# A change to a kernel

A Trainium2 kernel in Tile. Each change is traced through the code before it is run; then its result is given, and at the end why.

## The inputs

From the reference program:

~~~python
kernel_name = 'mk_conv_preact_d4_conv_nchw64_d9e0af'
~~~

The reference program's inputs, by name, type and shape:

~~~text
x: float32 [16, 64, 128, 128]
L0_conv_conv_w: float32 [64, 64]
L2_conv_W: float32 [64, 64, 3, 3]
L2_conv_b: float32 [64]
L3_conv_w_bin: float32 [64, 64, 3, 3]
L3_conv_w1x1: float32 [64, 64, 1, 1]
L3_conv_b1x1: float32 [64]
L3_conv_gamma: float32 [64]
L3_conv_beta: float32 [64]
~~~

## The kernel

This version passes the check below.

~~~python
from collections import deque
from contextlib import ExitStack
import numpy as np
import concourse.bass as bass
import concourse.tile as tile
from concourse import mybir
from concourse._compat import with_exitstack
F32 = mybir.dt.float32
AF = mybir.ActivationFunctionType
ALU = mybir.AluOpType
AX = mybir.AxisListType
B, C, H, W = 16, 64, 128, 128
P = 128
HW = H * W
HH = H // 2
NP = H // 2
R = 8
NS = HH // R
EARLY = 3
CP = 4
GN_EPS = 1e-5
BN_EPS = 1e-5
TO_SLOTS = [(0, 0, 1, 0), (0, 1, 0, 0), (0, 1, 1, 1), (1, 0, 0, 1), (1, 0, 1, 2), (1, 1, 0, 2)]
TO_PAIRS = [(0, 0, 0, 1), (0, 0, 1, 0), (0, 1, 0, 0), (1, 0, 1, 2), (1, 1, 0, 2), (1, 1, 1, 1)]
PLANE = NP * W
def single(table, n):
    for o in range(2):
        planes = [i for m, i, half, _ in table if (m, half) == (n, o)]
        if len(planes) == 1:
            return o, planes[0]
NAMES = [("I", P), ("same", P), ("hsame", P), ("gavg", P), ("gmean", P), ("bnavg", P), ("Id", C), ("q", 1),
         ("keep0", 1), ("keep1", 1), ("left", 1), ("right", 1), ("I3", 3 * P), ("lower", 1), ("upper", 1)]
AT = {}
K_END = 0
for _n, _w in NAMES:
    AT[_n] = (K_END, K_END + _w)
    K_END += _w
class InOrder:
    def __init__(self, tc, engine):
        self.tc, self.engine = tc, engine
    def __getattr__(self, name):
        call = getattr(self.engine, name)
        def ordered(*args, **kwargs):
            return self.tc.keep_in_program_order(call(*args, **kwargs))
        return ordered
def constants():
    k = np.zeros((P, K_END), np.float32)
    p = np.arange(P)
    ch = p % C
    def put(name, a):
        k[:, AT[name][0]:AT[name][1]] = a
    same = ch[:, None] == ch[None, :]
    pair = ch[:, None] // 2 == ch[None, :] // 2
    put("I", np.eye(P))
    put("same", same)
    put("hsame", 0.5 * same)
    put("gavg", 0.25 * pair)
    put("gmean", pair / (2.0 * HW))
    put("bnavg", (ch[:, None] == (p // 2)[None, :]) / (B * HW))
    put("Id", ch[:, None] == np.arange(C)[None, :])
    put("q", 0.25)
    put("keep0", (~((ch >= C // 4) & (ch < C // 2)))[:, None])
    put("keep1", (~(ch < C // 4))[:, None])
    left, right = ch < C // 4, (ch >= C // 4) & (ch < C // 2)
    put("left", left[:, None])
    put("right", right[:, None])
    put("I3", np.concatenate([np.eye(P) * m[:, None] for m in (left, ~left & ~right, right)], axis=1))
    put("lower", (p < C)[:, None])
    put("upper", (p >= C)[:, None])
    return k
@with_exitstack
def tile_kernel(ctx: ExitStack, tc: tile.TileContext, x, cw_h, w2_t, b2, wbin_t, w1_t, b1, gamma, beta, consts, out):
    nc = tc.nc
    pe, dve, act, sp, pool = (InOrder(tc, e) for e in (nc.tensor, nc.vector, nc.scalar, nc.sync, nc.gpsimd))
    PSUM = bass.MemoryType.PSUM
    cpool = ctx.enter_context(tc.tile_pool(name="cpool", bufs=1))
    dram = ctx.enter_context(tc.tile_pool(name="dram", bufs=1, space=bass.MemoryType.DRAM))
    small = ctx.enter_context(tc.tile_pool(name="small", bufs=4))
    kc = cpool.tile([P, K_END], F32, name="kc")
    def k(name):
        return kc[:, AT[name][0]:AT[name][1]]
    def const(shape, name):
        return cpool.tile(shape, F32, name=name)
    cwh = const([P, C], "cwh")
    b2_sb, b1_sb, gamma_sb, beta_sb = (const([P, 1], n) for n in ("b2_sb", "b1_sb", "gamma_sb", "beta_sb"))
    bn_sum = cpool.tile([P, B * NS], F32, name="bn_sum")
    bn_sq = cpool.tile([P, B * NS], F32, name="bn_sq")
    x2_d = [dram.tile([W + (2 * C + 1) * PLANE], F32, name=f"x2_d{b}") for b in range(B)]
    x3_d = [dram.tile([C * HW], F32, name=f"x3_d{b}") for b in range(B)]
    y_d = [dram.tile([C * HW], F32, name=f"y_d{b}") for b in range(B)]
    def flat(ap):
        return ap.rearrange("p j w -> p (j w)")
    def halves(d, h, r0, n):
        v = d[0:C * HW].rearrange("(c r) -> c r", r=HW)
        return v[:, (h * HH + r0) * W:(h * HH + r0 + n) * W]
    def pairs(d, s):
        return d.rearrange("(c j s w) -> c j s w", j=NP, s=2, w=W)[:, :, s, :]
    def planes(d, shift=0):
        return d[W + shift:W + shift + 2 * C * PLANE].rearrange("(p j w) -> p j w", j=NP, w=W)
    wpool = ctx.enter_context(tc.tile_pool(name="wpool", bufs=1))
    xin = ctx.enter_context(tc.tile_pool(name="xin", bufs=2))
    work = ctx.enter_context(tc.tile_pool(name="work", bufs=2))
    ring = ctx.enter_context(tc.tile_pool(name="ring", bufs=2))
    stp = ctx.enter_context(tc.tile_pool(name="stp", bufs=2))
    ps_two = ctx.enter_context(tc.tile_pool(name="ps_two", bufs=2, space=PSUM))
    ps_one = ctx.enter_context(tc.tile_pool(name="ps_one", bufs=1, space=PSUM))
    ps_po = ctx.enter_context(tc.tile_pool(name="ps_po", bufs=1, space=PSUM))
    ps_g = ctx.enter_context(tc.tile_pool(name="ps_g", bufs=1, space=PSUM))
    ps_sm = ctx.enter_context(tc.tile_pool(name="ps_sm", bufs=1, space=PSUM))
    def sv(name, n=1):
        return small.tile([P, n], F32, tag=name, name=name)
    def cols(o):
        return slice(o * C, (o + 1) * C)
    last = [1]
    def small_product(dst, wt, src):
        for o in (1 - last[0], last[0]):
            pe.matmul(dst[cols(o)], wt[:, cols(o)], src, start=True, stop=True)
        last[0] = o
    bank = ps_sm.tile([P, 512], F32, name="bank")
    turn = [0]
    def sm(n, rows=P):
        if n > 8:
            return bank[0:rows, P:P + n]
        turn[0] = (turn[0] + 1) % 16
        return bank[0:rows, 8 * turn[0]:8 * turn[0] + n]
    xw = wpool.tile([P, W // 2, C + 1, 2], F32, name="xw")
    pool.memset(xw[:, :, C, :], 1.0)
    wb = work.tile([P, R + 1, W + 2], F32, tag="u", name="wb")
    wb = flat(wb)[0:C, 0:9 * C].rearrange("p (y x c) -> p y x c", y=3, x=3)
    w1 = work.tile([P, R, W + 2], F32, tag="e", name="w1", bufs=1)[0:C, 0, 0:C]
    sp.dma_start(kc[:, 0:P], consts[:, 0:P])
    pool.dma_start(kc[:, P:K_END], consts[:, P:K_END])
    for t, src in ((wb, wbin_t), (w1, w1_t), (cwh, cw_h)):
        pool.dma_start(t, src)
    junk = wpool.tile([P, R * W], mybir.dt.bfloat16, name="junk")
    wbd = wpool.tile([P, P], F32, name="wbd")
    pool.memset(wbd, 0.0)
    w2 = wpool.tile([P, 3, 3, P], F32, name="w2")
    w3 = wpool.tile([P, 3, 3, P], F32, name="w3")
    pool.memset(w3, 0.0)
    xh = wpool.tile([P, 3, R + 2, W + 2], F32, name="xh")
    pool.memset(xh, 0.0)
    pool.memset(w2, 0.0)
    for t, src in ((b2_sb, b2), (b1_sb, b1), (gamma_sb, gamma), (beta_sb, beta)):
        pool.dma_start(t, src)
    for slot, i, o, ky in TO_SLOTS:
        pool.dma_start(w2[i * C:(i + 1) * C, slot, :, o * C:(o + 1) * C], w2_t[:, ky])
    w0 = wpool.tile([P, P], F32, name="w0")
    pool.memset(w0, 0.0)
    diffs, twins = {}, {}
    for name in ("d2", "d3"):
        diffs[name] = wpool.tile([P, 2, CP, W + 2], F32, name=name)
        pool.memset(diffs[name], 0.0)
        twins[name] = wpool.tile([P, 2, CP, W + 2], F32, name=f"q{name}")
        pool.memset(twins[name], 0.0)
    def weights_of_layer_3():
        for ky in range(3):
            pw = sm(3 * C, rows=C).rearrange("p (k c) -> p k c", k=3)
            for kx in range(3):
                pe.matmul(pw[:, kx, :], wb[:, ky, kx, :], w1, start=True, stop=True)
            for slot, i, o, kk in TO_PAIRS:
                if kk == ky:
                    dve.tensor_copy(w3[i * C:(i + 1) * C, slot, :, o * C:(o + 1) * C], pw)
    wm = wpool.tile([P, 3, P], F32, name="wm")
    packed = {}
    def other_weights():
        for n in range(2):
            o = 1 - single(TO_SLOTS, n)[0]
            dve.tensor_copy(wm[:, :, cols(o)], w2[:, n, :, cols(o)])
        for name, w, table in (("pk2", w2, TO_SLOTS), ("pk3", w3, TO_PAIRS)):
            dve.tensor_add(w[:, 2], w[:, 0], w[:, 1])
            packed[name] = wpool.tile([P, 2, C], F32, name=name)
            for n in range(2):
                o, i = single(table, n)
                for kx, half in ((1, i), (0, 1 - i)):
                    dve.tensor_copy(
                        packed[name][half * C:(half + 1) * C, n], w[i * C:(i + 1) * C, n, kx, o * C:(o + 1) * C]
                    )
    chains = []
    def tick():
        for c in list(chains):
            if next(c, chains) is chains:
                chains.remove(c)
    def rstd(mE, eps):
        me = sv("me", 2)
        dve.tensor_copy(me, mE)
        nv = sv("nv")
        dve.scalar_tensor_tensor(nv, me[:, 0:1], me[:, 0:1], me[:, 1:2], op0=ALU.mult, op1=ALU.subtract)
        var = sv("var")
        dve.tensor_scalar(var, nv, -1.0, eps, op0=ALU.mult, op1=ALU.add)
        sd = sv("sd")
        act.activation(sd, var, AF.Sqrt)
        yield
        r0 = sv("r0")
        dve.reciprocal(r0, sd)
        e = sv("e")
        dve.scalar_tensor_tensor(e, var, r0, r0, op0=ALU.mult, op1=ALU.mult)
        dve.tensor_scalar(e, e, -0.5, 1.5, op0=ALU.mult, op1=ALU.add)
        r = sv("r")
        dve.tensor_mul(r, r0, e)
        return r, me[:, 0:1]
    def coefficients(st, put, back=None):
        s2 = sv("s2", 2)
        dve.tensor_reduce(s2, st, axis=AX.X, op=ALU.add)
        yield
        pm = sm(2)
        small_product(pm, k("gmean"), s2)
        yield
        r, mean = yield from rstd(pm, GN_EPS)
        co = sv("co", 2) if back is None else sv("co2", 6)
        dve.tensor_copy(co[:, 0:1], r)
        dve.scalar_tensor_tensor(co[:, 1:2], mean, -1.0, r, op0=ALU.mult, op1=ALU.mult)
        if back is not None:
            dve.reciprocal(co[:, 2:3], r)
            dve.tensor_mul(co[:, 3:4], co[:, 2:3], k("left"))
            dve.tensor_mul(co[:, 4:5], co[:, 2:3], k("right"))
            dve.tensor_add(co[:, 5:6], mean, back)
        put(co)
    lead = {}
    def gram_chain(b, pg):
        gs = stp.tile([P, C + 1], F32, tag="gs", name=f"gs_{b}", bufs=1)
        dve.tensor_copy(gs, pg)
        if b > 1:
            yield
        gd = sm(C + 1)
        small_product(gd, k("same"), gs)
        yield
        g = stp.tile([P, C + 1], F32, tag="g", name=f"g_{b}", bufs=1)
        dve.tensor_scalar_mul(g, gd, 1.0 / HW)
        mu = g[:, C:C + 1]
        st = sv("st0", 2)
        dve.tensor_copy(st[:, 0:1], mu)
        junk0 = stp.tile([P, C], F32, tag="junk0", name=f"junk0_{b}", bufs=1)
        dve.scalar_tensor_tensor(
            junk0, g[:, 0:C], 1.0, k("Id"), op0=ALU.mult, op1=ALU.mult, accum_out=st[:, 1:2]
        )
        if b > 1:
            yield
        pm = sm(2)
        small_product(pm, k("gavg"), st)
        yield
        r, mean = yield from rstd(pm, GN_EPS)
        vv = sv("vv", 5)
        dve.tensor_scalar_mul(vv[:, 0:1], mu, -1.0)
        dve.tensor_sub(vv[:, 1:2], mu, mean)
        dve.tensor_copy(vv[:, 2:3], mu)
        dve.tensor_sub(vv[:, 3:4], mu, mean)
        dve.tensor_scalar_mul(vv[:, 4:5], mean, -1.0)
        if b > 1:
            yield
        pr = sm(2 * P, rows=2)
        pe.matmul(pr[:, 0:P], vv[:, 0:2], k("hsame"), start=True, stop=True)
        pe.matmul(pr[:, P:2 * P], vv[:, 2:4], k("hsame"), start=True, stop=True)
        yield
        rw = stp.tile([2, 2 * P], F32, tag="rw", name=f"rw_{b}", bufs=1)
        dve.tensor_copy(rw, pr)
        if b > 1:
            yield
        pc = sm(C)
        pe.matmul(pc, rw[:, 0:P], rw[:, P:P + C], start=True, stop=True)
        yield
        cs = stp.tile([P, 2, C], F32, tag="cs", name=f"cs_{b}", bufs=1)
        for s in range(2):
            dve.tensor_add(cs[:, s, :], pc, g[:, 0:C])
        rc = stp.tile([P, C], F32, tag="rc", name=f"rc_{b}", bufs=1)
        dve.tensor_scalar(rc, cwh, r, 0.5, op0=ALU.mult, op1=ALU.mult)
        csf = cs.rearrange("p s c -> p (s c)")
        if b > 1:
            yield
        pq = sm(C)
        small_product(pq, csf, rc)
        yield
        r2 = sv("r2")
        dve.tensor_mul(r2, r, r)
        for s in range(2):
            rows = slice(s * C, (s + 1) * C)
            dve.tensor_scalar_mul(wbd[rows, rows], pq[rows], r2[rows])
        ad = stp.tile([P, C], F32, tag="ad", name=f"ad_{b}", bufs=1)
        dve.scalar_tensor_tensor(ad, pq, r2, k("Id"), op0=ALU.mult, op1=ALU.add)
        abd = stp.tile([P, P], F32, tag="abd", name=f"abd_{b}", bufs=EARLY + 3)
        dve.tensor_add(abd, wbd, k("I"))
        if b > 1:
            yield
        pd = sm(C + 3)
        small_product(pd[:, 0:C], csf, ad)
        small_product(pd[:, C:C + 2], abd, vv[:, 2:4])
        small_product(pd[:, C + 2:C + 3], wbd, vv[:, 4:5])
        yield
        pp = stp.tile([P, 2, C], F32, tag="pp", name=f"pp_{b}", bufs=1)
        for s in range(2):
            dve.tensor_mul(pp[:, s, :], pd[:, 0:C], ad)
        av = sv("av", 3)
        dve.tensor_copy(av, pd[:, C:C + 3])
        if b > 1:
            yield
        pk = sm(1)
        small_product(pk, pp.rearrange("p s c -> p (s c)"), k("q"))
        if b > 1:
            yield
        bias = sv("bias")
        dve.tensor_copy(bias, av[:, 2:3])
        st1 = sv("st1", 2)
        dve.tensor_add(st1[:, 0:1], av[:, 0:1], bias)
        t = sv("t1")
        dve.scalar_tensor_tensor(t, av[:, 1:2], av[:, 1:2], pk, op0=ALU.mult, op1=ALU.subtract)
        dve.scalar_tensor_tensor(
            st1[:, 1:2], st1[:, 0:1], st1[:, 0:1], t, op0=ALU.mult, op1=ALU.subtract
        )
        if b > 1:
            yield
        pm = sm(2)
        small_product(pm, k("gavg"), st1)
        yield
        r, mean = yield from rstd(pm, GN_EPS)
        co = stp.tile([P, 4], F32, tag="co1", name=f"co1_{b}", bufs=EARLY + 3)
        dve.tensor_copy(co[:, 0:1], r)
        dve.tensor_sub(co[:, 1:2], bias, mean)
        dve.tensor_mul(co[:, 1:2], co[:, 1:2], r)
        dve.reciprocal(co[:, 2:3], r)
        dve.tensor_copy(co[:, 3:4], mean)
        lead[b] = abd, co
    def gram_product(pg, w):
        s = w % 2
        pe.matmul(
            pg[s * C:(s + 1) * C, :], xw[:, w // 2, 0:C, s], xw[:, w // 2, :, s],
            start=(w < 2), stop=(w >= W - 2),
        )
        last[0] = s
    def rows_to_columns(b, m, t):
        act.copy(
            xw[:, :, m * C // 8:(m + 1) * C // 8, :].rearrange("p w c t -> p c w t"),
            t.rearrange("p c (w t) -> p c w t", t=2),
        )
    def first_gram():
        pg = ps_g.tile([P, CP, W], F32, tag="g", name="pg_0")[:, 0, 0:C + 1]
        src = []
        t = sv("sd")
        dve.memset(t, 1.0)
        act.activation(t, t, AF.Sqrt)
        for m in range(NS):
            t = ring.tile([P, 2, CP, W], F32, tag="x3", name=f"x_first_{m}", bufs=NS + 2)
            t = t.rearrange("p a j w -> p (a j w)")
            for h in range(2):
                sp.dma_start(t[h * C:(h + 1) * C], halves(x[0].rearrange("c h w -> (c h w)"), h, m * R, R))
            src.append(t)
        for m in range(NS + 1):
            if m < NS:
                two = ps_two.tile([P, 2, CP, W], F32, tag="two", name=f"turned_{m}").rearrange("p a j w -> p (a j) w")
                for j in range(R):
                    pe.transpose(two[:, j], src[m][:, j * P:(j + 1) * P], k("I"))
                for h, copy in ((0, dve.tensor_copy), (1, act.copy)):
                    copy(xw[:, m * R:(m + 1) * R, 0:C, h], two[:, :, h * C:(h + 1) * C])
            if m > 0:
                for w in range(2 * R * (m - 1), 2 * R * m):
                    gram_product(pg, w)
        run(Front, 0, Front.first, 0)
        rows = []
        for m in range(NS):
            t = ring.tile([P, C // 8, W], F32, tag="x3", name=f"xr_1_{m}", bufs=NS + 2)
            sp.dma_start(t, x[1].rearrange("c h w -> h c w")[:, m * C // 8:(m + 1) * C // 8, :])
            rows.append(t)
        for link, _ in enumerate(gram_chain(0, pg)):
            if link in (2, 3, 4, 5, 6, 7):
                rows_to_columns(1, link - 2, rows[link - 2])
        for m in range(6, NS):
            rows_to_columns(1, m, rows[m])
    class Gram:
        first, last = 0, NS + 1
        def __init__(self, b):
            self.b, self.xr, self.w = b, {}, 0
        def at(self, i, q):
            b = self.b
            CG = C // 8
            if i < NS:
                if q == 0 and i != 1:
                    for m in range(i + (1 if i == 2 else 2) if i else 0, min(i + 3, NS)):
                        t = xin.tile([P, CG, W], F32, tag="xr", name=f"xr_{b}_{m}", bufs=3)
                        sp.dma_start(t, x[b].rearrange("c h w -> h c w")[:, m * CG:(m + 1) * CG, :])
                        self.xr[m] = t
                if q == 3 and i > 0:
                    for m in (0, 1) if i == 1 else (i,):
                        rows_to_columns(b, m, self.xr.pop(m))
                return
            n = 4 * (i - NS) + q
            if n == 0:
                self.pg = ps_g.tile([P, CP, W], F32, tag="g", name=f"pg_{b}")[:, 0, 0:C + 1]
            for _ in range(22 if n < 4 else 20 if n < 6 else 0):
                gram_product(self.pg, self.w)
                self.w += 1
            if n == 6:
                chains.append(gram_chain(b, self.pg))
    lo, hi = slice(0, C), slice(C, P)
    coefs2, coefs3 = {}, {}
    class Front:
        first, last = -3, NS
        def __init__(self, b):
            self.b, self.xs, self.po, self.x2 = b, {}, {}, {}
            self.st = stp.tile([P, 2, NS], F32, tag="st2", name=f"st2_{b}")
        def chunk(self, i):
            return xh[:, (self.b * NS + i) % 3]
        def normalized(self, dst, src, rows=slice(0, P)):
            act.activation(dst, src, AF.Identity, bias=self.co[rows, 1:2], scale=self.co[rows, 0:1])
        def load(self, i):
            b = self.b
            t = xin.tile([P, R, W], F32, tag="x", name=f"x_{b}_{i}")
            for h in range(2):
                sp.dma_start(flat(t[h * C:(h + 1) * C]), halves(x[b].rearrange("c h w -> (c h w)"), h, i * R, R))
            self.xs[i] = t
        def mix(self, i, g):
            if self.b == i == 0:
                if g == 0:
                    self.two = ps_two.tile([P, 2, CP, W], F32, tag="two", name="po_0_0")
                po = self.two[:, g]
            else:
                po = ps_po.tile([P, CP, W], F32, tag="po", name=f"po_{self.b}_{i}_{g}")
            small_product(po, self.abd, self.xs[i][:, g * CP:(g + 1) * CP, :])
            self.po[i, g] = po
        def prepare(self, i, g):
            po = self.po[i, g]
            self.normalized(self.chunk(i)[:, 1 + g * CP:1 + (g + 1) * CP, 1:1 + W], po)
            if g == 0 and i > 0:
                self.normalized(self.chunk(i - 1)[:, R + 1, 1:1 + W], po[:, 0, :])
            if g == 1 and i + 1 < NS:
                self.normalized(self.chunk(i + 1)[:, 0, 1:1 + W], po[:, CP - 1, :])
        def at(self, i, q):
            b = self.b
            if q == 0:
                if i == -3:
                    self.xe = xin.tile([P, W], F32, tag="xe", name=f"xe_{b}", bufs=1)
                    sp.dma_start(self.xe[lo], x[b][:, HH, :])
                    sp.dma_start(self.xe[hi], x[b][:, HH - 1, :])
                    sp.dma_start(x2_d[b][0:W].rearrange("(p w) -> p w", p=1), w0[0:1, 0:W])
                if i + 3 < NS:
                    self.load(i + 3)
                if -1 <= i < NS - 1:
                    self.prepare(i + 1, 1)
                if 1 <= i:
                    self.store(i - 1)
                    act.activation(
                        junk.rearrange("p (j w) -> p j w", w=W), self.x2.pop(i - 1), AF.Square,
                        accum_out=self.st[:, 1, i - 1:i],
                    )
                if i == NS:
                    chains.append(coefficients(self.st, lambda co: coefs2.update({b: co}), b2_sb))
            if q == 1 and -2 <= i < NS - 2:
                if i == -2:
                    self.abd, self.co = lead.pop(b)
                    self.pe = ps_g.tile([P, CP, W], F32, tag="g", name=f"pe_{b}")[:, 0, :]
                    small_product(self.pe, self.abd, self.xe)
                self.mix(i + 2, 0)
            if q == 2:
                if i == -2:
                    nc.gpsimd.memset(self.chunk(0)[lo, 0, :], 0.0)
                    self.normalized(self.chunk(0)[hi, 0, 1:1 + W], self.pe[hi], hi)
                    self.pel = small.tile([P, W], F32, tag="pel", name=f"pel_{b}", bufs=1)
                    self.normalized(self.pel[lo], self.pe[lo], lo)
                if i == NS - 2:
                    nc.gpsimd.memset(self.chunk(NS - 1)[hi, R + 1, :], 0.0)
                    act.copy(self.chunk(NS - 1)[lo, R + 1, 1:1 + W], self.pel[lo])
            if 0 <= i < NS:
                self.sobel(i, q)
            if q == 2 and -2 <= i < NS - 2:
                self.prepare(i + 2, 0)
            if q == 3 and -2 <= i < NS - 2:
                self.mix(i + 2, 1)
                self.xs.pop(i + 2)
        def sobel(self, i, q):
            b = self.b
            v = self.chunk(i)
            if q == "first of 0":
                self.u = work.tile([P, R + 1, W + 2], F32, tag="u", name=f"u_{b}_{i}")
                self.e = work.tile([P, R, W + 2], F32, tag="e", name=f"e_{b}_{i}", bufs=1)
                dve.scalar_tensor_tensor(
                    self.u, v[:, 1:R + 2, :], 3.0, v[:, 0:R + 1, :], op0=ALU.mult, op1=ALU.add
                )
                dve.tensor_sub(self.e, v[:, 2:R + 2, :], v[:, 0:R, :])
            h, p = self.u[:, 0:R, :], self.e[:, :, 0:W + 1]
            gx, gy = h[:, :, 0:W], p[:, :, 0:W]
            if q == 1:
                dve.scalar_tensor_tensor(h, h, 3.0, self.u[:, 1:R + 1, :], op0=ALU.mult, op1=ALU.add)
                dve.scalar_tensor_tensor(p, self.e[:, :, 1:W + 2], 3.0, p, op0=ALU.mult, op1=ALU.add)
                dve.tensor_sub(gx, h[:, :, 2:W + 2], gx)
                dve.scalar_tensor_tensor(gy, gy, 3.0, p[:, :, 1:W + 1], op0=ALU.mult, op1=ALU.add)
            if q == "first of 2":
                act.activation(gx, gx, AF.Abs)
                act.activation(gy, gy, AF.Abs)
            if q == 2:
                dve.scalar_tensor_tensor(
                    gx, v[:, 1:1 + R, 1:1 + W], self.co[:, 2:3], gx, op0=ALU.mult, op1=ALU.add
                )
            if q == 3:
                dve.scalar_tensor_tensor(
                    gx, gy, self.co[:, 3:4], gx, op0=ALU.add, op1=ALU.add, accum_out=self.st[:, 0, i:i + 1]
                )
                self.x2[i] = gx
        def store(self, i):
            d = planes(x2_d[self.b]).rearrange("(c s) j w -> c s j w", s=2)
            for h in range(2):
                for s in range(2):
                    j0 = (h * HH + i * R) // 2
                    sp.dma_start(
                        d[:, s, j0:j0 + R // 2, :],
                        self.x2[i][h * C:(h + 1) * C].rearrange("p (j s) w -> p s j w", s=2)[:, s],
                    )
    def by_parity(t):
        v = t[:, 0:R, :].rearrange("p (j s) w -> p s j w", s=2)
        return v[:, 0], v[:, 1]
    def difference(name, n, t, m=CP):
        even, odd = by_parity(t)
        after = t[:, 1:R + 1, :].rearrange("p (j s) w -> p s j w", s=2)[:, 1]
        dve.tensor_sub(diffs[name][:, n, 0:m, 1:1 + W], (after if n else even)[:, 0:m], odd[:, 0:m])
    def taps(o, p, wts, srcs, pad=0):
        made = []
        for kx in (1, 0, 2):
            o0, o1 = (0, W) if kx == 1 else (1, W) if kx == 0 else (0, W - 1)
            for wt, src in zip(wts, srcs):
                made.append((
                    p[cols(o), :, o0:o1], wt[:, kx, cols(o)], src[:, :, o0 + kx - 1 + pad:o1 + kx - 1 + pad]
                ))
        return made
    def issue(halves):
        n = [0, 0]
        while n[0] < len(halves[0]) or n[1] < len(halves[1]):
            o = 1 - last[0]
            if n[o] == len(halves[o]):
                o = last[0]
            dst, wt, src = halves[o][n[o]]
            n[o] += 1
            pe.matmul(dst, wt, src, start=(n[o] == 1), stop=(n[o] == len(halves[o])))
            last[0] = o
    def products(p, wts, srcs):
        issue([taps(o, p, wts, srcs) for o in range(2)])
    def shared(p, wt, t, m=CP):
        products(p[:, 0:m], [wt], [by_parity(t)[1][:, 0:m]])
    def own(p, n, table, wt, name, m=CP, both=None):
        d, q, pk = diffs[name][:, n, 0:m], twins[name][:, n, 0:m], packed[f"pk{name[1]}"][:, n]
        o, _ = single(table, n)
        some = [None, None]
        some[1 - o] = taps(1 - o, p[:, 0:m], [wt[:, n] if both is None else both], [d], 1)
        some[o] = [
            (p[cols(o), 0:m], pk, q[:, :, 1:1 + W]),
            (p[cols(o), 0:m, 0:W - 1], wt[:, n, 2, cols(o)], d[:, :, 2:1 + W]),
        ]
        issue(some)
    tiles3 = {}
    class Layer2:
        first, last = -2, NS
        def __init__(self, b):
            self.b, self.v, self.whole, self.edges, self.p = b, {}, {}, {}, {}
            self.st = stp.tile([P, 2, NS], F32, tag="st3", name=f"st3_{b}")
            tiles3[b] = []
        def load(self, i):
            b = self.b
            N = (R + 1) * W + 2
            t = ring.tile([P, N], F32, tag="v2", name=f"v2_{b}_{i}", bufs=3)
            for c0, c1, shift in ((0, C // 4, 1), (C // 4, C // 2, -1), (C // 2, C, 0)):
                cut = R * W + 1 - shift
                parts = [(0, i * R, N)] if i + 1 < NS else [(0, i * R, cut), (cut, -R, N)]
                for at, j, end in parts:
                    for s in range(2):
                        first = j * W + at - 1 + shift
                        src = x2_d[b][W + first:W + first + 2 * C * PLANE].rearrange("(c s n) -> s c n", s=2, n=PLANE)
                        sp.dma_start(t[s * C + c0:s * C + c1, at:end], src[s, c0:c1, 0:end - at])
            self.v[i] = t[:, 1:N - 1].rearrange("p (j w) -> p j w", w=W)
            self.whole[i] = t
        def store(self, i):
            d, t = x3_d[self.b], tiles3[self.b][i]
            for s in range(2):
                v = pairs(d, 1)[:, i * R:(i + 1) * R, :].rearrange("c (n s) w -> c s n w", s=2)
                sp.dma_start(v[:, s], t[hi, s])
            for s in range(2):
                j = i * R + 1 + s
                m = CP if i + 1 < NS or s == 0 else CP - 1
                if j + 2 * m <= NP:
                    v = pairs(d, 0)[:, j:j + 2 * m, :].rearrange("c (n s) w -> c s n w", s=2)[:, 0]
                else:
                    v = pairs(d, 0)[:, j - 1:j - 1 + 2 * m, :].rearrange("c (n s) w -> c s n w", s=2)[:, 1]
                sp.dma_start(v, t[lo, s, 0:m])
            if i + 1 == NS:
                sp.dma_start(pairs(d, 0)[:, 0:1, :], t[lo, 1, CP - 1:CP])
        def twin(self, n):
            d, q = diffs["d2"], twins["d2"]
            _, i = single(TO_SLOTS, n)
            pool.dma_start(flat(q[cols(i), n]), flat(d[cols(i), n]))
            pool.dma_start(
                flat(q[cols(1 - i), n])[:, 1:CP * (W + 2)], flat(d[cols(i), n])[:, 0:CP * (W + 2) - 1]
            )
        def square(self, i):
            act.activation(
                junk, tiles3[self.b][i].rearrange("p s j w -> p (s j w)"), AF.Square,
                accum_out=self.st[:, 1, i:i + 1],
            )
        def at(self, i, q):
            b = self.b
            closing = i + 1 == NS
            m = CP - 1 if closing else CP
            if q == 0:
                if 1 <= i:
                    two = self.p.pop(i - 1)[0]
                    e = self.edges.pop(i - 1).rearrange("p t (m n) -> p t n m", n=2)
                    for side, w in ((0, 0), (1, W - 1)):
                        dve.tensor_add(two[:, :, :, w], two[:, :, :, w], e[:, side])
                    x3 = ring.tile([P, 2, CP, W], F32, tag="x3", name=f"x3_{b}_{i - 1}", bufs=NS + 2)
                    tiles3[b].append(x3)
                    dve.scalar_tensor_tensor(
                        x3.rearrange("p s j w -> p s (j w)"), two.rearrange("p s j w -> p s (j w)"), 1.0,
                        self.c.unsqueeze(1).to_broadcast([P, 2, CP * W]),
                        op0=ALU.mult, op1=ALU.add, accum_out=self.st[:, 0, i - 1:i],
                    )
                if 0 <= i < NS:
                    difference("d2", 0, self.v[i], m)
                    self.twin(0)
            if q == 1:
                if i == 0:
                    self.wi = stp.tile([P, 2, 3, P], F32, tag="wi", name=f"wi_{b}", bufs=1)
                    for n, base in ((0, w2[:, 2]), (1, wm)):
                        dve.scalar_tensor_tensor(
                            self.wi[:, n].rearrange("p k o -> p (k o)"), k("I3"), self.co[:, 2:3],
                            base.rearrange("p k o -> p (k o)"), op0=ALU.mult, op1=ALU.add,
                        )
                if -1 <= i < NS - 1:
                    if i == -1:
                        self.co = coefs2.pop(b)
                    t, f = self.v[i + 1], self.whole.pop(i + 1)
                    act.activation(f, f, AF.Identity, bias=self.co[:, 1:2], scale=self.co[:, 0:1])
                    e = stp.tile([P, 2, R], F32, tag="edges", name=f"edges_{b}_{i + 1}", bufs=3)
                    for side, at in ((0, 0), (1, W + 1)):
                        for rows, j in ((lo, 1), (hi, 0)):
                            n = at + j * W
                            pool.tensor_scalar_mul(
                                e[rows, side], f[rows, n:n + (R - 1) * W + 1:W], self.co[rows, 3 + side:4 + side]
                            )
                    self.edges[i + 1] = e
                    pool.tensor_scalar_mul(t[:, :, 0], t[:, :, 0], k("keep0"))
                    pool.tensor_scalar_mul(t[:, :, W - 1], t[:, :, W - 1], k("keep1"))
                if i + 2 < NS:
                    self.load(i + 2)
                if i == NS:
                    self.square(i - 1)
                    chains.append(coefficients(self.st, lambda co: coefs3.update({b: co})))
            if q == 2:
                if 0 <= i < NS:
                    t = self.v[i]
                    one = ps_one.tile([P, CP, W], F32, tag="one", name=f"one2_{b}_{i}")
                    two = ps_two.tile([P, 2, CP, W], F32, tag="two", name=f"two2_{b}_{i}")
                    self.p[i] = two, one
                    shared(one, self.wi[:, 0], t, m)
                    if closing:
                        small_product(one[:, m, :], w0, t[:, R, :])
                    both = self.wi[:, 1]
                    own(two[:, 1], 1, TO_SLOTS, w2, "d2", m, both)
                    if closing:
                        p = two[:, 1, m:CP]
                        issue([taps(0, p, [both], [t[:, R:R + 1, :]]), taps(1, p, [both], [t[:, R - 1:R, :]])])
                if 1 <= i < NS:
                    self.square(i - 1)
                if 1 <= i:
                    self.store(i - 1)
            if q == 3:
                if 0 <= i < NS:
                    t = self.v.pop(i)
                    two, one = self.p[i]
                    both = self.wi[:, 1]
                    own(two[:, 0], 0, TO_SLOTS, w2, "d2", m, both)
                    if closing:
                        p, srcs = two[:, 0, m:CP], [t[:, R - 2:R - 1, :], t[:, R - 1:R, :]]
                        issue([taps(0, p, [w2[:, 0], both], srcs), taps(1, p, [both, w2[:, 1]], srcs)])
            if q == "first of 3" and 0 <= i < NS:
                self.c = ring.tile([P, CP * W], F32, tag="c2", name=f"c2_{b}_{i}", bufs=1)
                act.activation(self.c, flat(self.p[i][1]), AF.Identity, bias=self.co[:, 5:6])
            if q == "last of 3" and -1 <= i < NS - 1:
                difference("d2", 1, self.v[i + 1], CP if i + 2 < NS else CP - 1)
                self.twin(1)
    class Layer3:
        first, last = -1, NS
        def __init__(self, b):
            self.b, self.v, self.p, self.y = b, {}, {}, {}
        def prepare(self, i):
            b, tiles = self.b, tiles3[self.b]
            t = ring.tile([P, R + 1, W], F32, tag="v3", name=f"v3_{b}_{i}")
            self.v[i] = t
            def norm(dst, src, co):
                act.activation(dst, src, AF.Identity, bias=co[:, 1:2], scale=co[:, 0:1])
            if i == 0:
                self.co = coefs3.pop(b)
                self.edge = {}
                for half in ("lower", "upper"):
                    self.edge[half] = sv(f"edge_{half}", 2)
                    dve.tensor_scalar_mul(self.edge[half], self.co, k(half))
                norm(t[:, 0, :], tiles[NS - 1][:, 1, CP - 1, :], self.edge["lower"])
            else:
                norm(t[:, 0, :], tiles[i - 1][:, 1, CP - 1, :], self.co)
            v = t[:, 1:R + 1, :].rearrange("p (n s) w -> p s n w", s=2)
            norm(v[:, 0], tiles[i][:, 0], self.co)
            m = CP if i + 1 < NS else CP - 1
            norm(v[:, 1, 0:m], tiles[i][:, 1, 0:m], self.co)
            if m < CP:
                norm(t[:, R, :], tiles[i][:, 1, m, :], self.edge["upper"])
        def twin(self, n):
            d, q = diffs["d3"], twins["d3"]
            _, i = single(TO_PAIRS, n)
            act.copy(q[cols(i), n, :, 1:1 + W], d[cols(i), n, :, 1:1 + W])
            act.copy(q[cols(1 - i), n, :, 2:2 + W], d[cols(i), n, :, 1:1 + W])
        def at(self, i, q):
            b = self.b
            n = b * NS + i
            if q == 0 and 0 <= i < NS:
                self.twin(1)
                t = self.v[i]
                one = ps_one.tile([P, CP, W], F32, tag="one", name=f"one3_{b}_{i}")
                two = ps_two.tile([P, 2, CP, W], F32, tag="two", name=f"two3_{b}_{i}")
                self.p[i] = two, one
                shared(one, w3[:, 2], t)
                own(two[:, 0], 0, TO_PAIRS, w3, "d3")
            if q == 1:
                if 0 <= i < NS:
                    two, one = self.p[i]
                    own(two[:, 1], 1, TO_PAIRS, w3, "d3")
                    self.v.pop(i)
                    self.c = ring.tile([P, CP * W], F32, tag="c3", name=f"c3_{b}_{i}", bufs=1)
                    act.activation(self.c, flat(one), AF.Identity, bias=b1_sb)
                if i + 1 < NS:
                    self.prepare(i + 1)
                if 1 <= i:
                    y = self.y.pop(i - 1)
                    for s in range(2):
                        for z in range(2):
                            v = pairs(y_d[b], s)[:, (i - 1) * R:i * R, :].rearrange("c (n z) w -> c z n w", z=2)
                            sp.dma_start(v[:, z], y[s * C:(s + 1) * C, z])
            if q == 2:
                if 0 <= i < NS:
                    y = ring.tile([P, 2, CP, W], F32, tag="y", name=f"y_{b}_{i}")
                    self.y[i] = y
                    two = self.p.pop(i)[0].rearrange("p s j w -> p s (j w)")
                    dve.scalar_tensor_tensor(
                        y.rearrange("p s j w -> p s (j w)"), two, 1.0,
                        self.c.unsqueeze(1).to_broadcast([P, 2, CP * W]),
                        op0=ALU.mult, op1=ALU.add, accum_out=bn_sum[:, n:n + 1],
                    )
                if i + 1 < NS:
                    difference("d3", 0, self.v[i + 1])
            if q == 3:
                if i + 1 < NS:
                    self.twin(0)
                    difference("d3", 1, self.v[i + 1])
                if 0 <= i < NS:
                    act.activation(
                        junk, self.y[i].rearrange("p s j w -> p (s j w)"), AF.Square,
                        accum_out=bn_sq[:, n:n + 1],
                    )
    starts = ((Layer3, 35), (Layer2, 25), (Front, 15))
    live = {}
    def run(stage, b, i, q):
        if 0 <= b < B and stage.first <= i <= stage.last:
            if (stage, b) not in live:
                live[stage, b] = stage(b)
            live[stage, b].at(i, q)
    first_gram()
    pace = {}
    at = 12
    for b in range(1, B):
        pace[b] = at, 2 if b <= 2 * EARLY else 1
        at += NS // pace[b][1] + (2 if b == 2 * EARLY else 0)
    last_one = NS * (B - 1) + starts[0][1]
    steps = last_one + NS + 1
    N = R * W
    parts = [(b, q) for b in range(B) for q in range(C * HW // P // N)]
    room, loaded = deque(), deque()
    def whole(d, q):
        return d.rearrange("(p n) -> p n", p=P)[:, q * N:(q + 1) * N]
    def rest(pool, tag, shape, bufs, n=None):
        for m in range(bufs if n is None else n):
            t = pool.tile([P] + shape, F32, tag=tag, name=f"end_{tag}_{len(room)}", bufs=bufs)
            while len(t.shape) > 2:
                t = t.rearrange("p a b c -> p (a b) c" if len(t.shape) == 4 else "p a b -> p (a b)")
            room.append(t[:, 0:N])
    def slices(t, n):
        room.extend(t[:, j * N:(j + 1) * N] for j in range(n))
    fetched = [0]
    def fetch():
        n = fetched[0]
        if n < len(parts):
            b, q = parts[n]
            yt, rt = room.popleft(), room.popleft()
            sp.dma_start(yt, whole(y_d[b], q))
            sp.dma_start(rt, whole(x3_d[b], q))
            loaded.append((yt, rt))
            fetched[0] += 1
    for step in range(starts[2][1] - 2, steps):
        for q in range(4):
            for b in range(B):
                i = step - starts[2][1] - NS * b
                if 0 <= i < NS and q in (0, 2):
                    live[Front, b].sobel(i, f"first of {q}")
                if q == 3:
                    run(Layer2, b, step - starts[1][1] - NS * b, "first of 3")
            for stage, at in starts:
                for b in range(B):
                    run(stage, b, step - at - NS * b, q)
            if q == 3:
                for b in range(B):
                    run(Layer2, b, step - starts[1][1] - NS * b, "last of 3")
            for b in range(1, B):
                at, n = pace[b]
                for m in range(n):
                    v = 4 * n * (step - at) + n * q + m
                    if b > 1 or v >= 4 * NS:
                        run(Gram, b, v // 4, v % 4)
            if step == starts[2][1] - 1 and q == 1:
                weights_of_layer_3()
                other_weights()
            tick()
            if step == last_one and q == 0:
                slices(xw.rearrange("p w c t -> p (w c t)"), 8)
                slices(xh.rearrange("p a j w -> p (a j w)"), 3)
                rest(xin, "x", [R, W], 2)
                rest(xin, "xr", [C // 8, W], 3)
                rest(work, "u", [R + 1, W + 2], 2)
                rest(work, "e", [R, W + 2], 1)
                rest(ring, "v2", [(R + 1) * W + 2], 3)
                for t in (diffs["d2"], twins["d2"]):
                    slices(t.rearrange("p n j w -> p (n j w)"), 1)
            if step >= last_one and q == 2:
                n = 3 if step == last_one else 1 if step < last_one + NS - 2 else 0
                rest(ring, "x3", [2, CP, W], NS + 2, n)
            if step >= last_one and len(room) > 1:
                fetch()
    while chains:
        tick()
    rest(ring, "x3", [2, CP, W], NS + 2, NS + 2 - 3 - (NS - 3))
    rest(ring, "y", [2, CP, W], 2)
    rest(ring, "v3", [R + 1, W], 2)
    while len(room) > 1:
        fetch()
    mv = cpool.tile([P, 2], F32, name="mv")
    dve.tensor_reduce(mv[:, 0:1], bn_sum, axis=AX.X, op=ALU.add)
    dve.tensor_reduce(mv[:, 1:2], bn_sq, axis=AX.X, op=ALU.add)
    pm = sm(2)
    pe.matmul(pm, k("bnavg"), mv, start=True, stop=True)
    me = cpool.tile([P, 2], F32, name="me_bn")
    dve.tensor_copy(me, pm)
    var = cpool.tile([P, 1], F32, name="var_bn")
    dve.scalar_tensor_tensor(var, me[:, 0:1], me[:, 0:1], me[:, 1:2], op0=ALU.mult, op1=ALU.subtract)
    dve.tensor_scalar(var, var, -1.0, BN_EPS, op0=ALU.mult, op1=ALU.add)
    sd = cpool.tile([P, 1], F32, name="sd_bn")
    act.activation(sd, var, AF.Sqrt)
    r0 = cpool.tile([P, 1], F32, name="r0_bn")
    dve.reciprocal(r0, sd)
    e = cpool.tile([P, 1], F32, name="e_bn")
    dve.scalar_tensor_tensor(e, var, r0, r0, op0=ALU.mult, op1=ALU.mult)
    dve.tensor_scalar(e, e, -0.5, 1.5, op0=ALU.mult, op1=ALU.add)
    sc = cpool.tile([P, 1], F32, name="sc")
    dve.tensor_mul(sc, r0, e)
    dve.tensor_mul(sc, sc, gamma_sb)
    sh = cpool.tile([P, 1], F32, name="sh")
    dve.tensor_mul(sh, me[:, 0:1], sc)
    dve.tensor_sub(sh, beta_sb, sh)
    for b, q in parts:
        yt, rt = loaded.popleft()
        act.activation(yt, yt, AF.Relu, bias=sh, scale=sc)
        dve.scalar_tensor_tensor(rt, yt, 255.0, rt, op0=ALU.min, op1=ALU.add)
        sp.dma_start(whole(out[b].rearrange("c h w -> (c h w)"), q), rt)
        room.extend((yt, rt))
        if len(room) > 8:
            fetch()
def kernel(x, L0_conv_conv_w, L2_conv_W, L2_conv_b, L3_conv_w_bin, L3_conv_w1x1, L3_conv_b1x1, L3_conv_gamma,
           L3_conv_beta):
    import concourse.bacc as bacc
    from concourse.bass_utils import run_bass_kernel_spmd
    def laid(a):
        return np.ascontiguousarray(a)
    def both(a):
        return laid(np.tile(np.asarray(a).reshape(C, -1), (2, 1)))
    def twice(a):
        return laid(np.repeat(np.asarray(a).reshape(C, -1), 2, axis=0))
    given = {
        "x": laid(x),
        "cw_h": both(np.asarray(L0_conv_conv_w).T),
        "w2_t": laid(np.asarray(L2_conv_W).transpose(1, 2, 3, 0)),
        "b2": both(L2_conv_b),
        "wbin_t": laid(np.asarray(L3_conv_w_bin).transpose(0, 2, 3, 1)),
        "w1_t": laid(np.asarray(L3_conv_w1x1).reshape(C, C).T),
        "b1": both(L3_conv_b1x1),
        "gamma": twice(L3_conv_gamma),
        "beta": twice(L3_conv_beta),
        "consts": constants(),
    }
    nc = bacc.Bacc("TRN2", target_bir_lowering=False, num_devices=1)
    args = {
        n: nc.dram_tensor(f"in_{n}", a.shape, mybir.dt.from_np(a.dtype), kind="ExternalInput").ap()
        for n, a in given.items()
    }
    out = nc.dram_tensor("out_0", (B, C, H, W), F32, kind="ExternalOutput").ap()
    with tile.TileContext(nc) as tc:
        tile_kernel(tc, **args, out=out)
    res = run_bass_kernel_spmd(nc, [{f"in_{n}": a for n, a in given.items()}], core_ids=[0])
    return res.results[0]["out_0"]
~~~

## The check

Each version is built for the chip and then run in the instruction-level simulator with its race detector on. The run must end, and the outputs must be finite and agree with the reference within bounds. A version can fail by a data race, a semaphore race, a deadlock, NaN or inf, wrong values, a read of memory that it has not written, or a refusal by the build. The simulator fills memory that was never written with NaN and refuses most reads of bytes that still belong to an earlier tile. Tile gives a tile its slot at its first write; tiles of one tag take their slots in the order in which the code first writes them, while other ready work may be reordered; a deadlock over slots is found when the kernel is built. The race detector takes semaphore waits and drains, with what follows from them, as order. Queue order serves between TensorE's matmuls and transposes, except in the row-tile case below; on another engine it does not order a compute instruction's write after an earlier compute instruction's read, whatever the distance. It also counts as data races, when nothing orders them, two engines on one PSUM bank and 32-partition quadrant, reads included; two matmuls from different row tiles of one tiling mode into one bank and quadrant; and two Pool instructions in which different Q7 cores both read or both write the same 16 partitions, the cores being counted from each operand's start partition. A wait on an engine's compute instruction covers its earlier compute instructions. Most reads of SBUF or PSUM bytes last written under another tensor's name are refused, padding included.

## Change 1, to the kernel above

~~~diff
--- before.py
+++ after.py
@@ -160,20 +160,20 @@
                 pe.matmul(pw[:, kx, :], wb[:, ky, kx, :], w1, start=True, stop=True)
             for slot, i, o, kk in TO_PAIRS:
                 if kk == ky:
-                    dve.tensor_copy(w3[i * C:(i + 1) * C, slot, :, o * C:(o + 1) * C], pw)
+                    act.copy(w3[i * C:(i + 1) * C, slot, :, o * C:(o + 1) * C], pw)
     wm = wpool.tile([P, 3, P], F32, name="wm")
     packed = {}
     def other_weights():
         for n in range(2):
             o = 1 - single(TO_SLOTS, n)[0]
-            dve.tensor_copy(wm[:, :, cols(o)], w2[:, n, :, cols(o)])
+            pool.tensor_copy(wm[:, :, cols(o)], w2[:, n, :, cols(o)])
         for name, w, table in (("pk2", w2, TO_SLOTS), ("pk3", w3, TO_PAIRS)):
             dve.tensor_add(w[:, 2], w[:, 0], w[:, 1])
             packed[name] = wpool.tile([P, 2, C], F32, name=name)
             for n in range(2):
                 o, i = single(table, n)
                 for kx, half in ((1, i), (0, 1 - i)):
-                    dve.tensor_copy(
+                    pool.tensor_copy(
                         packed[name][half * C:(half + 1) * C, n], w[i * C:(i + 1) * C, n, kx, o * C:(o + 1) * C]
                     )
     chains = []
@@ -331,6 +331,7 @@
             xw[:, :, m * C // 8:(m + 1) * C // 8, :].rearrange("p w c t -> p c w t"),
             t.rearrange("p c (w t) -> p c w t", t=2),
         )
+    rows = []
     def first_gram():
         pg = ps_g.tile([P, CP, W], F32, tag="g", name="pg_0")[:, 0, 0:C + 1]
         src = []
@@ -354,16 +355,14 @@
                 for w in range(2 * R * (m - 1), 2 * R * m):
                     gram_product(pg, w)
         run(Front, 0, Front.first, 0)
-        rows = []
+        live[Front, 0].load(1)
         for m in range(NS):
             t = ring.tile([P, C // 8, W], F32, tag="x3", name=f"xr_1_{m}", bufs=NS + 2)
             sp.dma_start(t, x[1].rearrange("c h w -> h c w")[:, m * C // 8:(m + 1) * C // 8, :])
             rows.append(t)
         for link, _ in enumerate(gram_chain(0, pg)):
-            if link in (2, 3, 4, 5, 6, 7):
+            if link in (2, 3, 4, 5, 6):
                 rows_to_columns(1, link - 2, rows[link - 2])
-        for m in range(6, NS):
-            rows_to_columns(1, m, rows[m])
     class Gram:
         first, last = 0, NS + 1
         def __init__(self, b):
@@ -407,10 +406,8 @@
                 sp.dma_start(flat(t[h * C:(h + 1) * C]), halves(x[b].rearrange("c h w -> (c h w)"), h, i * R, R))
             self.xs[i] = t
         def mix(self, i, g):
-            if self.b == i == 0:
-                if g == 0:
-                    self.two = ps_two.tile([P, 2, CP, W], F32, tag="two", name="po_0_0")
-                po = self.two[:, g]
+            if self.b == 0 and (i, g) in ((0, 1), (1, 0)):
+                po = ps_two.tile([P, 2, CP, W], F32, tag="two", name=f"po_0_{i}_{g}")[:, 0]
             else:
                 po = ps_po.tile([P, CP, W], F32, tag="po", name=f"po_{self.b}_{i}_{g}")
             small_product(po, self.abd, self.xs[i][:, g * CP:(g + 1) * CP, :])
@@ -430,7 +427,7 @@
                     sp.dma_start(self.xe[lo], x[b][:, HH, :])
                     sp.dma_start(self.xe[hi], x[b][:, HH - 1, :])
                     sp.dma_start(x2_d[b][0:W].rearrange("(p w) -> p w", p=1), w0[0:1, 0:W])
-                if i + 3 < NS:
+                if i + 3 < NS and i + 3 not in self.xs:
                     self.load(i + 3)
                 if -1 <= i < NS - 1:
                     self.prepare(i + 1, 1)
@@ -806,24 +803,27 @@
                     v = 4 * n * (step - at) + n * q + m
                     if b > 1 or v >= 4 * NS:
                         run(Gram, b, v // 4, v % 4)
-            if step == starts[2][1] - 1 and q == 1:
+            if step == starts[2][1] and q < 3:
+                rows_to_columns(1, NS - 3 + q, rows[NS - 3 + q])
+            if step == starts[2][1] + 1 and q == 1:
                 weights_of_layer_3()
                 other_weights()
             tick()
-            if step == last_one and q == 0:
+            if step == last_one - NS and q == 0:
                 slices(xw.rearrange("p w c t -> p (w c t)"), 8)
                 slices(xh.rearrange("p a j w -> p (a j w)"), 3)
                 rest(xin, "x", [R, W], 2)
                 rest(xin, "xr", [C // 8, W], 3)
                 rest(work, "u", [R + 1, W + 2], 2)
                 rest(work, "e", [R, W + 2], 1)
+            if step == last_one and q == 0:
                 rest(ring, "v2", [(R + 1) * W + 2], 3)
                 for t in (diffs["d2"], twins["d2"]):
                     slices(t.rearrange("p n j w -> p (n j w)"), 1)
             if step >= last_one and q == 2:
                 n = 3 if step == last_one else 1 if step < last_one + NS - 2 else 0
                 rest(ring, "x3", [2, CP, W], NS + 2, n)
-            if step >= last_one and len(room) > 1:
+            if step >= last_one - NS and q == 3 and len(room) > 1:
                 fetch()
     while chains:
         tick()
~~~

### Trace

1. The hunks in order, without judgement.
   - `weights_of_layer_3`: the copies from `pw` (PSUM `bank`, columns 128 to 320) into `w3` move from VectorE to ScalarE.
   - `other_weights`: the `wm` and `packed` copies move from VectorE to Pool, all SBUF to SBUF.
   - `rows` moves out of `first_gram`. Tiles `xr_1_m` (tag `x3`, 10 slots) stay in use longer.
   - `first_gram`: adds `live[Front, 0].load(1)` (tag `x`, 2 slots). Links 2 to 6 convert m = 0 to 4, and the final loop over m = 6, 7 is gone.
   - `mix`: for image 0, `(0,1)` and `(1,0)` use tag `two`; `(0,0)` goes to tag `po`.
   - `Front.at`: a load is skipped if already in `xs`.
   - Main loop: rows 5, 6, 7 are converted at step 15, q 0 to 2. The weights move from step 14, q 1 to step 16, q 1.
   - End: Front buffers enter `room` at step 147, and `fetch` runs only at q 3 from step 147.

2. Operands of the moved copies. `pw` is PSUM fp32, which ScalarE may read, and the output is SBUF fp32. 128 + 192 = 320 fp32 fits in the 512 of the bank. The Pool copies touch only `w2`, `w3`, `wm` and `packed`, all SBUF, so the rule that GpSimd has no PSUM port is not broken.

3. Do the Pool copies put different Q7 cores on one group of partitions? The `wm` copies span 128 partitions, so cores 4 to 7 take 64 to 127. `single(TO_SLOTS, 0)` is (0, 1), so the first `pk2` copy reads `w2[64:128]` and writes `packed[64:128]`, with cores 0 to 3 counted from the start. The bytes differ: `wm` reads columns 64 to 127 of slot 0, `pk2` columns 0 to 63. No data dependency ties the two. The Trainium skill's page on the GPSIMD engine says consecutive Pool instructions are no barrier between cores. The printed lines do not show whether a wait is added here, so this stays a possible fault.

4. Rows of image 1. Links 2 to 6 give m = 0, 1, 2, 3, 4; step 15 gives 5, 6, 7 at q 0, 1, 2. `pace[1]` is (12, 2), so v reaches 32 at step 16, q 0, where the first `gram_product` of image 1 reads `xw`. All eight conversions come earlier. The next `x3` tile after the `xr_1` ones is `x3_0_0` at Layer2 i = 1, step 26, well after the last read. Coverage and slots hold.

5. Early load. `run(Front, 0, -3, 0)` loads chunk 0 and the new line loads chunk 1: two tiles in two slots. At step 13 (i = -2) chunk 1 is in `xs` and is skipped. At step 14 chunk 2 is requested; chunk 0 was last read by `mix(0, 1)` at step 13, q 3, which is earlier in the code. No cycle arises here.

6. PSUM tiles of `mix`. `po_0_0_0` takes the `po` bank at step 13, q 1 and is read by `prepare(0, 0)` at q 2. `po_0_0_1` and `po_0_1_0` each take a two-bank `two` slot, free once the `turned` copies are done. `po_0_1_1` reuses `po` at step 14, q 3. `[:, 0]` has shape [P, CP, W], as the reader expects. The banks sum to 4 + 1 + 1 + 1 + 1 = 8.

7. Where do the weight inputs live? `wb = work.tile([P, R + 1, W + 2], F32, tag="u", name="wb")` is one of two `u` slots. `w1 = work.tile([P, R, W + 2], F32, tag="e", name="w1", bufs=1)` is the only `e` slot. Both are filled by Pool DMAs at the start. The only reader is `pe.matmul(pw[:, kx, :], wb[:, ky, kx, :], w1, ...)`, now run at `step == starts[2][1] + 1`, i.e. step 16, q 1.

8. When is `e` needed again? At step 15, q 0, i = 0 for image 0, so `sobel(0, "first of 0")` runs. It creates `u_0_0`, which takes the second `u` slot, and `e_0_0` with `bufs=1`. Its first write is `dve.tensor_sub(self.e, ...)`. That write needs the slot of `w1`, whose release needs the nine matmuls of step 16. Before the change those matmuls stood at step 14, ahead of this write.

9. Could PE simply run those matmuls sooner? `pe` is an `InOrder` wrapper, so they follow every earlier PE instruction. Following these:
   - VectorE is in program order and stops at the write of `e_0_0`.
   - Step 15, q 1: `mix(2, 0)` can run, because `prepare(1, 1)` at q 0 frees `po_0_1_1`.
   - Step 15, "first of 2": `act.activation(gx, gx, AF.Abs)` needs the VectorE work of q 1, which is behind the stopped write. ScalarE is in program order as well, and stops.
   - `prepare(2, 0)` at q 2 is behind it on ScalarE, so `po_0_2_0` is never read.
   - Step 15, q 3: `mix(2, 1)` needs the single `po` slot held by `po_0_2_0`, so PE stops.
   - The step 16 matmuls that read `w1` are behind `mix(2, 1)`.

   The cycle is closed: `e_0_0` waits for `w1`, `w1` for the step 16 matmuls, these for `mix(2, 1)`, that for `prepare(2, 0)`, that for Abs, and that for `e_0_0`.

10. Does `u` add another? `u_0_1` is first written at step 16, q 0, the third tile of two slots. It needs the slot of `wb`, also read only at q 1. `u_0_1` is thus another tile whose slot waits on a later reader, but `e_0_0` stops first.

11. The end. `last_one` is 155, so the pool of buffers opens at step 147. Image 15's Front ends at 15 + 120 + 8 = 143, and its `xw`, `x`, `xr`, `u` and `e` tiles are no longer written by stages. 8 slices of `xw` use 8192 of 8320 elements. The first parts fetched are of image 0, stored long before. Nothing fails here.

12. Weighing. The Pool core question of step 3 is only possible and would show in the simulator. The slot cycle of steps 8 and 9 holds on every schedule, since tags are filled in code order and all three engines are pinned to program order. It is met while the kernel is built. The forecast is a deadlock over the `e` slot held by `w1`.

Verdict before the run: it deadlocks (chance of passing: 3 in 100).

### Result

The version deadlocked.

~~~text
DeadlockException: Deadlock detected!
Tile e_0_0_589 (needed by I-591, InstTensorTensor from kernel.py::44) is waiting for a slot of tag 'e' of pool 'work' (bufs=1); all of that tag's slots are held by w1_153.
Tile po_0_2_1_613 (needed by I-614, InstMatmult from kernel.py::44) is waiting for a slot of tag 'po' of pool 'ps_po' (bufs=1); all of that tag's slots are held by po_0_2_0_598.
Tile x_0_4_620 (needed by I-621, InstDMACopy from kernel.py::44) is waiting for a slot of tag 'x' of pool 'xin' (bufs=2); all of that tag's slots are held by x_0_2_575, x_0_3_592.
If the tiles on a line above must be live at the same time, raise bufs= for their tag or give some of them another tag.
  line 894, in kernel: with tile.TileContext(nc) as tc:
~~~

## Trying a fix

Steps 7 to 9 found this fault. They match the message: `e_0_0_589` lacks the one `e` slot held by `w1_153`, while `po_0_2_1_613` waits on `po_0_2_0_598`; `x_0_4_620` queues behind. Step 10 names `wb` in `u`. Both inputs need slots that stay unclaimed until step 16 has passed.

~~~diff
--- before.py
+++ after.py
@@ -126,7 +126,7 @@
     xw = wpool.tile([P, W // 2, C + 1, 2], F32, name="xw")
     pool.memset(xw[:, :, C, :], 1.0)
-    wb = work.tile([P, R + 1, W + 2], F32, tag="u", name="wb")
-    wb = flat(wb)[0:C, 0:9 * C].rearrange("p (y x c) -> p y x c", y=3, x=3)
-    w1 = work.tile([P, R, W + 2], F32, tag="e", name="w1", bufs=1)[0:C, 0, 0:C]
+    wb = ring.tile([P, (R + 1) * W + 2], F32, tag="v2", name="wb", bufs=3)
+    wb = wb[0:C, 0:9 * C].rearrange("p (y x c) -> p y x c", y=3, x=3)
+    w1 = ring.tile([P, CP * W], F32, tag="c2", name="w1", bufs=1)[0:C, 0:C]
     sp.dma_start(kc[:, 0:P], consts[:, 0:P])
     pool.dma_start(kc[:, P:K_END], consts[:, P:K_END])
~~~

Tag `v2` is first used by a stage at step 23 and `c2` at step 25, both after the matmuls of step 16, so `e` and `u` start free and no slot waits on a later reader. The 576 and 64 columns fit in 1154 and 512, and SBUF does not grow. The main risk is step 3: the full `wm` copies and the half `packed` copies on Pool may be counted as a core race that the deadlock hid. Chance of passing: 62 in 100.

The patched version passed the check.

The run confirms that the deadlock is gone and that the check accepts the Pool copies; the patched version was not run on a chip. The patch cures the fault for the check and keeps the weights at step 16 and the rest of the change. Moving `w1` answers the message. "Both inputs need slots" is too strong: `u_0_1` can take the slot of `u_0_0`, so the `wb` move was not needed for this cycle, though no run tested it alone.

## Why change 1 failed

The rule that decides is that tag slots are filled in code order while the queues are pinned to program order; it comes from the check's description and from `InOrder`. Before the change the same `w1` line was protected by the matmuls standing at step 14, ahead of the first write of `self.e`.

On a chip. The build stops while the instructions are being ordered, so no program exists and nothing reaches a chip.

The trace in hindsight. The forecast of the trace was right, and step 9 decided it.

Step 10 is false where it says of `u_0_1` "It needs the slot of `wb`". The other slot, held by `u_0_0`, comes free after `store(0)` and its Square at step 16, q 0, and neither depends on `u_0_1`. The message names no `u` tile.

Step 3 left a Pool core race open. The patched version keeps those copies unchanged, so the check accepts them.

To carry over. When the last reader of a tile is moved later, compare its new place with the first write of the next tile under the same tag that can find no other slot free, and follow each in-order queue from that write back to the reader.
